# Regrouping the PSUM banks of the convolution, transpose and low-rank products in a raw-semaphore fused conv and LoRA-FFN kernel

A Trainium2 kernel in raw Bass, reviewed for correctness before it was run.

## The reference

~~~python
import numpy as np
import jax
import jax.numpy as jnp
def _softmax(x, axis=-1):
    return jax.nn.softmax(x, axis=axis)
def _gelu(x):
    return jax.nn.gelu(x, approximate=True)
def _silu(x):
    return jax.nn.silu(x)
def _sigmoid(x):
    return jax.nn.sigmoid(x)
def _layernorm(x, axis=-1, eps=1e-05):
    m = jnp.mean(x, axis=axis, keepdims=True)
    v = jnp.var(x, axis=axis, keepdims=True)
    return (x - m) / jnp.sqrt(v + eps)
def _scatter_add(tgt, idx, src, axis=0):
    return tgt.at[idx].add(src)
def _segment_sum(src, seg, n):
    return jax.ops.segment_sum(src, seg, n)
kernel_name = 'mk_adaln_ffn_d1_seqx_r2_ff45a4'
def setup_inputs(seed: int=0):
    np.random.seed(seed)
    _w = jnp.asarray
    def _rec_inputs():
        import jax
        import jax.numpy as jnp
        _rk = jax.random.key(seed)
        x = -0.000125 + 0.9999 * jax.random.normal(jax.random.fold_in(_rk, 1), (32, 128, 2048), jnp.float32)
        _lenS = 128 - jax.random.randint(jax.random.fold_in(_rk, 7), (32,), 0, max(1, 128 // 4) + 1, jnp.int32)
        _lenS2 = 128 - jax.random.randint(jax.random.fold_in(_rk, 8), (32,), 0, max(1, 128 // 4) + 1, jnp.int32)
        cond_128 = 0.0061147 + 1.02565 * jax.random.normal(jax.random.fold_in(_rk, 11), (32, 128), jnp.float32)
        fside_S_0 = -0.022604 + 0.987366 * jax.random.normal(jax.random.fold_in(_rk, 12), (128,), jnp.float32)
        return (x, cond_128, fside_S_0)
    x, cond_128, fside_S_0 = _rec_inputs()
    def _L0_cond_setup():
        import jax, jax.numpy as jnp
        import numpy as np
        from jax import lax
        N, C_IN, L = (32, 128, 2048)
        C_OUT, K, GROUPS = (128, 9, 4)
        C_DIM, PAD, STRIDE = (128, 4, 1)
        key = jax.random.key(seed)
        k1, k2, k3, k4, k5 = jax.random.split(key, 5)
        x = jax.random.normal(k1, (N, C_IN, L), dtype=jnp.float32)
        c = jax.random.normal(k2, (N, C_DIM), dtype=jnp.float32)
        weight = jax.random.normal(k3, (C_OUT, C_IN // GROUPS, K), dtype=jnp.float32)
        c_weight = jax.random.normal(k4, (C_OUT, C_DIM), dtype=jnp.float32)
        bias = jax.random.normal(k5, (C_OUT,), dtype=jnp.float32)
        return {'x': x, 'c': c, 'weight': weight, 'c_weight': c_weight, 'bias': bias}
    _L0_cond_all = _L0_cond_setup()
    _L0_cond_in = {k: v for k, v in _L0_cond_all.items() if k in ('weight', 'c_weight')}
    del _L0_cond_all
    def _L0_ffn_setup():
        import jax, jax.numpy as jnp
        import numpy as np
        B, T, D_IN, D_OUT = (8, 1024, 2048, 2048)
        N_LORAS, RANK = (16, 32)
        SCALING = 1.0
        key = jax.random.key(seed)
        ks = jax.random.split(key, 8)
        std = 1.0 / D_IN ** 0.5
        x = jax.random.normal(ks[0], (B, T, D_IN), dtype=jnp.float32)
        idx = jax.random.randint(ks[1], (B,), 0, N_LORAS)
        gate = jax.nn.one_hot(idx, N_LORAS, dtype=jnp.float32)
        kernel = jax.random.normal(ks[2], (D_IN, D_OUT), dtype=jnp.float32) * std
        bias = jnp.zeros((D_OUT,), dtype=jnp.float32)
        lora_A = jax.random.normal(ks[3], (N_LORAS, RANK, D_IN), dtype=jnp.float32) * std
        lora_B = jax.random.normal(ks[4], (N_LORAS, D_OUT, RANK), dtype=jnp.float32) * 0.01
        lora_A_shared = jax.random.normal(ks[5], (RANK, D_IN), dtype=jnp.float32) * std
        lora_B_shared = jax.random.normal(ks[6], (D_OUT, RANK), dtype=jnp.float32) * 0.01
        return {'x': x, 'gate': gate, 'kernel': kernel, 'bias': bias, 'lora_A': lora_A, 'lora_B': lora_B, 'lora_A_shared': lora_A_shared, 'lora_B_shared': lora_B_shared}
    _L0_ffn_all = _L0_ffn_setup()
    _L0_ffn_in = {k: v for k, v in _L0_ffn_all.items() if k in ('gate', 'kernel', 'bias', 'lora_A', 'lora_B', 'lora_A_shared', 'lora_B_shared')}
    del _L0_ffn_all
    return {'x': x, 'cond_128': cond_128, 'fside_S_0': fside_S_0, 'L0_cond_weight': _L0_cond_in['weight'], 'L0_cond_c_weight': _L0_cond_in['c_weight'], 'L0_ffn_gate': _L0_ffn_in['gate'], 'L0_ffn_kernel': _L0_ffn_in['kernel'], 'L0_ffn_bias': _L0_ffn_in['bias'], 'L0_ffn_lora_A': _L0_ffn_in['lora_A'], 'L0_ffn_lora_B': _L0_ffn_in['lora_B'], 'L0_ffn_lora_A_shared': _L0_ffn_in['lora_A_shared'], 'L0_ffn_lora_B_shared': _L0_ffn_in['lora_B_shared']}
def reference(x, cond_128, fside_S_0, L0_cond_weight, L0_cond_c_weight, L0_ffn_gate, L0_ffn_kernel, L0_ffn_bias, L0_ffn_lora_A, L0_ffn_lora_B, L0_ffn_lora_A_shared, L0_ffn_lora_B_shared):
    import jax
    import jax.numpy as jnp
    def _L0_cond_ref(x, c, weight, c_weight, bias):
        import jax, jax.numpy as jnp
        import numpy as np
        from jax import lax
        N, C_IN, L = (32, 128, 2048)
        C_OUT, K, GROUPS = (128, 9, 4)
        C_DIM, PAD, STRIDE = (128, 4, 1)
        out = lax.conv_general_dilated(x, weight, window_strides=(STRIDE,), padding=[(PAD, PAD)], dimension_numbers=('NCH', 'OIH', 'NCH'), feature_group_count=GROUPS)
        ctx = jnp.einsum('nd,od->no', c, c_weight)
        out = out + ctx[:, :, None] + bias[None, :, None]
        return out
    def _L0_ffn_ref(x, gate, kernel, bias, lora_A, lora_B, lora_A_shared, lora_B_shared):
        import jax, jax.numpy as jnp
        import numpy as np
        B, T, D_IN, D_OUT = (8, 1024, 2048, 2048)
        N_LORAS, RANK = (16, 32)
        SCALING = 1.0
        base_out = jnp.matmul(x, kernel) + bias
        b = gate.shape[0]
        x_flat = x.reshape(b, -1, x.shape[-1])
        A_eff = jnp.einsum('bn,nri->bri', gate, lora_A)
        B_eff = jnp.einsum('bn,nor->bor', gate, lora_B)
        Ax = jnp.einsum('bri,bti->btr', A_eff, x_flat)
        delta_flat = jnp.einsum('bor,btr->bto', B_eff, Ax)
        Ax_s = jnp.einsum('ri,bti->btr', lora_A_shared, x_flat)
        delta_flat = delta_flat + jnp.einsum('or,btr->bto', lora_B_shared, Ax_s)
        delta = delta_flat.reshape(x.shape[:-1] + (kernel.shape[-1],))
        return base_out + (SCALING * delta).astype(base_out.dtype)
    x = x + _L0_ffn_ref(_L0_cond_ref(x, cond_128, L0_cond_weight, L0_cond_c_weight, fside_S_0), L0_ffn_gate, L0_ffn_kernel, L0_ffn_bias, L0_ffn_lora_A, L0_ffn_lora_B, L0_ffn_lora_A_shared, L0_ffn_lora_B_shared)
    return x
_drawn_inputs = setup_inputs
def setup_inputs(seed=0):
    import zlib
    import numpy as np
    out = dict(_drawn_inputs(seed))
    spreads = {'L0_ffn_bias': (0.0, 0.8)}
    factors = {}
    for name, (base, spread) in spreads.items():
        noise = np.random.default_rng([zlib.crc32(name.encode()), seed]).standard_normal(out[name].shape)
        drawn = base * np.exp(spread * noise) if base else spread * noise
        out[name] = jnp.asarray(drawn.astype(out[name].dtype))
    for name, factor in factors.items():
        out[name] = (out[name] * factor).astype(out[name].dtype)
    return out
~~~

## The kernel before

This version failed with a data race:

~~~text
PsumBankConflict: PSUM bank conflict (core 0): Activation READ(cps) and the earlier PE WRITE(cps) both use PSUM bank 4, partitions 0-31, and nothing orders them: the earlier instruction is PE instruction #287 and engine Activation is only synchronized with PE instructions through #278. Two engines may not access one 2048-byte PSUM bank within the same 32-partition quadrant at the same time, reads included and whether or not their bytes overlap (here partitions 0-127 on PE and 0-127 on Activation): the bank is one single-ported RAM per partition and the hardware does not arbitrate. On trn2 the NEFF runs to completion and NRT reports TRAINIUM_NC_ERROR_TYPE_PSUM_COLLISION (NRT_EXEC_COMPLETED_WITH_ERR, code 1004), a colliding read can return corrupted data and a colliding Activation or DVE write is mostly dropped; measured for every pairing of a PE write, an Activation read or write and a DVE read or write in one block, clean across quadrants and across banks. Order the two with a semaphore wait, or put them on different banks. (neuron-cc's scheduler fences such pairs, in a pass concourse does not run; Tile serializes the accesses to each PSUM bank.)
Prior Instruction I-2040 :  PE Matmult out=[dt.float32@cps_set:[[2048, 128], [1, 256]]] in=[dt.float32r@x_hi_set+2:[[1032, 128], [1, 256]], dt.float32r@cw_lo_set+1024:[[1536, 128], [1, 128]]] start_tensor_calc=False stop_tensor_calc=True tile_size=(128, 128) tile_position=(0, 0) 
[cut]
~~~

~~~python
from contextlib import ExitStack
import concourse.bass as bass
from concourse import mybir
F32 = mybir.dt.float32
F32R = mybir.dt.float32r
ALU = mybir.AluOpType
AX_X = mybir.AxisListType.X
P = 128
NS, CH, L = 32, 128, 2048
GR, TAPS, PAD = 4, 9, 4
GC = CH // GR
S4 = 4
HALF = L // 2
NQ = HALF // S4
QC = NQ // P
NCH = HALF // P
XW = HALF + PAD
XQ = NQ + 2
MB = L // 512
NB, RANK, NL = 8, 32, 16
SPB = NS // NB
R2 = 2 * RANK
TILES = 2 * NS
def build(nc, x, cond, conv_bias, conv_w, c_weight, gate, W, ffn_bias, lora_A, lora_B, lora_As, lora_Bs, out):
    mixed_A = nc.dram_tensor("mixed_A", (2, P, NCH, NB * RANK), F32, kind="Internal").ap()
    shared_A = nc.dram_tensor("shared_A", (P, 2 * NCH, RANK), F32, kind="Internal").ap()
    mixed_B = nc.dram_tensor("mixed_B", (NB * RANK, L), F32, kind="Internal").ap()
    shared_B = nc.dram_tensor("shared_B", (RANK, L), F32, kind="Internal").ap()
    partial_ax = nc.dram_tensor("partial_ax", (NS, R2, P), F32, kind="Internal").ap()
    with ExitStack() as ctx:
        def sb(name, shape, dt=F32):
            return ctx.enter_context(nc.sbuf_tensor(name, shape, dt))
        def sem(name):
            return ctx.enter_context(nc.semaphore(name))
        w_hi = sb("w_hi", [P, NCH, L], F32R)
        w_lo = sb("w_lo", [P, NCH, L], F32R)
        y_t = sb("y_t", [P, NCH, 2, P], F32R)
        stage = sb("stage", [P, 2, L])
        x_raw = sb("x_raw", [P, 4, XW])
        cv_xq = sb("cv_xq", [P, GR * NQ + GR * XQ])
        x_hi = sb("x_hi", [P, GR, XQ], F32R)
        x_lo = sb("x_lo", [P, GR, XQ], F32R)
        cw_hi = sb("cw_hi", [P, 3, GR, P], F32R)
        cw_lo = sb("cw_lo", [P, 3, GR, P], F32R)
        b_mat = sb("b_mat", [P, L])
        w_raw = sb("w_raw", [P, L])
        a_raw = sb("a_raw", [P, NCH, R2])
        a_parts = sb("a_parts", [P, NCH, 2 * R2], F32R)
        ident = sb("ident", [P, P])
        ax_tmp = sb("ax_tmp", [R2, 2 * P])
        ax = sb("ax", [P, P])
        ax_prev = sb("ax_prev", [R2, P])
        ctx_bias = sb("ctx_bias", [P, NS, GR])
        bias_col = sb("bias_col", [P, GR])
        gate_sb = sb("gate_sb", [NB, NL])
        rep = sb("rep", [P, RANK])
        gate_col = sb("gate_col", [P, NL // 4 * NB])
        acc = ctx.enter_context(nc.psum_tensor("acc", [P, MB, 512], F32))
        cps = ctx.enter_context(nc.psum_tensor("cps", [P, GR, 512], F32))
        conv_out = cv_xq[:, 0:GR * NQ].rearrange("p (g q) -> p g q", g=GR)
        x_quads = cv_xq[:, GR * NQ:].rearrange("p (g q) -> p g q", g=GR)
        w_stage = [w_raw, b_mat]
        x_flat = x_raw[:].rearrange("p s w -> p (s w)")
        y_f32 = y_t[:].bitcast(F32)
        y_hi_out = y_t[:, :, 0, :].rearrange("p k (g o) -> p g k o", g=GR)
        y_lo_out = y_t[:, :, 1, :].rearrange("p k (g o) -> p g k o", g=GR)
        y_hi_in = y_f32[:, :, 0, :].rearrange("p k (g o) -> p g k o", g=GR)
        turned = cps[:, :, NQ:2 * NQ].rearrange("p g (k o) -> p g k o", o=GC)
        W_v = W.rearrange("(h c q s) m -> h c s q m", h=2, c=QC, s=S4)
        wpad = cv_xq[:, 0:15 * GC].rearrange("p (k i) -> p k i", i=GC)
        cwT4 = cv_xq[:, 480:992]
        condT = cv_xq[:, 992:1024]
        bt = cv_xq[:, 0:1024]
        a_stage = cv_xq[:, 0:1024]
        G = cv_xq[:, 1024:2048]
        wraw = b_mat[:, 0:GC * TAPS].rearrange("p (i k) -> p k i", k=TAPS)
        cw_raw = b_mat[:, 288:416]
        cond_raw = b_mat[0:NS, 416:544]
        gate_exp = a_raw[0:NB].rearrange("p a b -> p (a b)")
        b_stage = a_raw[:].rearrange("p a b -> p (a b)")
        loraA_buf = [stage[:, 0, :], stage[:, 1, :], x_flat[:, 0:2048], x_flat[:, 2048:4096]]
        loraB_buf = [loraA_buf[1], loraA_buf[2], loraA_buf[3], loraA_buf[0]]
        As_raw = stage[0:RANK, 0, :]
        Bs_raw = stage[:, 1, 0:512]
        Bs_out = stage[:, 1, 512:1024]
        as_stage = cv_xq[:, 0:512]
        small_in = sem("small_in")
        la_raw_in = [sem(f"la_raw_in{i}") for i in range(4)]
        lb_raw_in = [sem(f"lb_raw_in{i}") for i in range(4)]
        as_raw_in = sem("as_raw_in")
        bs_raw_in = sem("bs_raw_in")
        id_ready = sem("id_ready")
        wpad_zero = sem("wpad_zero")
        wpad_ready = sem("wpad_ready")
        gexp_ready = sem("gexp_ready")
        rep_ready = sem("rep_ready")
        cwt_done = sem("cwt_done")
        ctxt_done = sem("ctxt_done")
        ctxt_ready = sem("ctxt_ready")
        gcol_done = sem("gcol_done")
        gcol_ready = sem("gcol_ready")
        ctx_done = sem("ctx_done")
        ctx_ready = sem("ctx_ready")
        g_ready = sem("g_ready")
        cw_hi_ready = sem("cw_hi_ready")
        cw_lo_ready = sem("cw_lo_ready")
        amix_done = sem("amix_done")
        amix_copied = sem("amix_copied")
        amix_out = sem("amix_out")
        as_done = sem("as_done")
        as_copied = sem("as_copied")
        as_out = sem("as_out")
        bt_done = sem("bt_done")
        bt_ready = sem("bt_ready")
        bmix_done = sem("bmix_done")
        bmix_copied = sem("bmix_copied")
        bmix_out = sem("bmix_out")
        bs_done = sem("bs_done")
        bs_copied = sem("bs_copied")
        bs_out = sem("bs_out")
        edge_zero = sem("edge_zero")
        w_in = [sem("w_in0"), sem("w_in1")]
        w_hi_ready = sem("w_hi_ready")
        w_lo_ready = sem("w_lo_ready")
        w_chunk_used = sem("w_chunk_used")
        x_in = [sem(f"x_in{i}") for i in range(4)]
        xq_act = sem("xq_act")
        xq_dve = sem("xq_dve")
        x_hi_ready = sem("x_hi_ready")
        x_lo_ready = sem("x_lo_ready")
        conv_done = sem("conv_done")
        conv_copied = sem("conv_copied")
        turn_done = sem("turn_done")
        y_hi_ready = sem("y_hi_ready")
        y_lo_ready = sem("y_lo_ready")
        a_in = sem("a_in")
        as_in = sem("as_in")
        a_hi_ready = sem("a_hi_ready")
        a_lo_ready = sem("a_lo_ready")
        ax_done = sem("ax_done")
        ax_upper = sem("ax_upper")
        ax_sum = sem("ax_sum")
        ax_ready = sem("ax_ready")
        ax_stored = sem("ax_stored")
        axp_in = sem("axp_in")
        bs_in = sem("bs_in")
        b_in = sem("b_in")
        ffn_done = sem("ffn_done")
        out_dve = sem("out_dve")
        out_act = sem("out_act")
        stored = [sem("stored0"), sem("stored1")]
        part_in = [sem("part_in0"), sem("part_in1")]
        pre_added = sem("pre_added")
        def phases(eng, step):
            for ph in range(2):
                with eng.Fori(0, NB - 1) as i:
                    for j in range(SPB):
                        step(i, ph, j)
                for j in range(SPB):
                    step(NB - 1, ph, j)
        def load_x(eng, n, ph, slot):
            src = x[n][:, 0:XW] if ph == 0 else x[n][:, L - XW:L]
            eng.dma_start(x_raw[:, slot, :], src).then_inc(x_in[slot], 16)
        block = ctx.enter_context(nc.Block())
        @block.sync
        def _(sp):
            sp.dma_start(b_mat[:, 0:GC * TAPS], conv_w.rearrange("o i k -> o (i k)")).then_inc(small_in, 16)
            sp.dma_start(cw_raw, c_weight).then_inc(small_in, 16)
            sp.dma_start(cond_raw, cond).then_inc(small_in, 16)
            sp.dma_start(gate_sb[:], gate).then_inc(small_in, 16)
            with nc.allow_non_contiguous_dma(reason="128 bias values, one per partition"):
                for s in range(S4):
                    sp.dma_start(bias_col[s * GC:(s + 1) * GC, :],
                                 conv_bias.rearrange("(g o) -> o g", g=GR)).then_inc(small_in, 16)
            for k in range(4):
                sp.dma_start(loraA_buf[k], lora_A[4 * k:4 * k + 4].rearrange("n r l -> (n r) l")).then_inc(la_raw_in[k], 16)
            for k in range(4):
                sp.wait_ge(amix_copied, k + 1)
                sp.dma_start(mixed_A[k // 2, :, 4 * (k % 2):4 * (k % 2) + 4, :],
                             a_stage.rearrange("p (k n) -> p k n", k=4)).then_inc(amix_out, 16)
                if k == 3:
                    sp.dma_start(As_raw, lora_As).then_inc(as_raw_in, 16)
            def load_lora_B(k):
                for m in range(4):
                    sp.dma_start(loraB_buf[k][:, 512 * m:512 * m + 512].rearrange("p (n r) -> p n r", r=RANK),
                                 lora_B[:, (4 * k + m) * P:(4 * k + m + 1) * P, :].rearrange("n p r -> p n r")
                                 ).then_inc(lb_raw_in[k], 16)
            for k in range(3):
                load_lora_B(k)
            sp.wait_ge(as_done, 1)
            load_lora_B(3)
            sp.wait_ge(as_copied, 1)
            sp.dma_start(shared_A, as_stage.rearrange("p (k r) -> p k r", r=RANK)).then_inc(as_out, 16)
            for k in range(8):
                sp.wait_ge(bmix_copied, k + 1)
                sp.dma_start(mixed_B.rearrange("(t p) m -> p t m", p=P)[:, :, 256 * k:256 * k + 256],
                             b_stage.rearrange("p (t m) -> p t m", t=2)).then_inc(bmix_out, 16)
                if k == 1:
                    sp.dma_start(Bs_raw.rearrange("p (k r) -> p k r", r=RANK),
                                 lora_Bs.rearrange("(k p) r -> p k r", p=P)).then_inc(bs_raw_in, 16)
                if k == 3:
                    load_x(sp, 0, 0, 0)
                if k == 5:
                    load_x(sp, 1, 0, 1)
                    load_x(sp, 2, 0, 2)
            sp.wait_ge(bs_copied, 1)
            for k in range(4):
                sp.dma_start(shared_B.rearrange("r (j k m) -> k r j m", k=4, m=P)[k],
                             Bs_out[k * RANK:(k + 1) * RANK].rearrange("r (j m) -> r j m", m=P)).then_inc(bs_out, 16)
            sp.wait_ge(amix_out, 64)
            sp.wait_ge(as_out, 16)
            sp.wait_ge(bmix_out, 128)
            sp.dma_start(a_raw[:, :, RANK:R2], shared_A[:, 0:NCH, :]).then_inc(as_in, 16)
            sp.dma_start(a_raw[:, :, 0:RANK], mixed_A[0, :, :, 0:RANK]).then_inc(a_in, 16)
            def step(i, ph, j):
                t = 32 * ph + 4 * i + j
                n = 4 * i + j
                last = type(i) is int
                if ph == 1 and not (last and j == 3):
                    sp.wait_ge(stored[(j + 1) % 2], 16 * (16 * ph + 2 * i + (j + 1) // 2))
                sp.wait_ge(out_dve, t)
                if not (last and j >= 1):
                    load_x(sp, n + 3, ph, (j + 3) % 4)
                elif ph == 0:
                    load_x(sp, j - 1, 1, (j + 3) % 4)
                if ph == 0:
                    sp.wait_ge(ax_ready, t + 1)
                    sp.dma_start(partial_ax[n], ax[0:R2, :]).then_inc(ax_stored, 16)
                elif not (last and j == 3):
                    sp.wait_ge(ax_ready, t + 1)
                    sp.dma_start(ax_prev[:], partial_ax[n + 1]).then_inc(axp_in, 16)
                    sp.dma_start(stage[:, (j + 1) % 2, :], out[n + 1]).then_inc(part_in[(j + 1) % 2], 16)
                if ph == 1 and j == 0:
                    sp.dma_start(b_mat[0:RANK, :], mixed_B.rearrange("(b r) m -> b r m", r=RANK)[i]).then_inc(b_in, 16)
                if j == 0 and not (last and ph == 1):
                    sp.wait_ge(a_lo_ready, 8 * ph + i + 1)
                    if last:
                        sp.dma_start(a_raw[:, :, RANK:R2], shared_A[:, NCH:2 * NCH, :]).then_inc(as_in, 16)
                        sp.dma_start(a_raw[:, :, 0:RANK], mixed_A[1, :, :, 0:RANK]).then_inc(a_in, 16)
                    else:
                        sp.dma_start(a_raw[:, :, 0:RANK],
                                     mixed_A[ph].rearrange("p k (b r) -> b p k r", r=RANK)[i + 1]).then_inc(a_in, 16)
                sp.wait_ge(out_dve, t + 1)
                if ph == 0:
                    sp.wait_ge(out_act, t + 1)
                sp.dma_start(out[n], stage[:, j % 2, :]).then_inc(stored[j % 2], 16)
                if ph == 0 and last and j == 3:
                    sp.wait_ge(stored[0], 16 * 16)
                    sp.dma_start(stage[:, 0, :], out[0]).then_inc(part_in[0], 16)
                    sp.wait_ge(ax_stored, 16 * NS)
                    sp.dma_start(ax_prev[:], partial_ax[0]).then_inc(axp_in, 16)
                    sp.wait_ge(w_lo_ready, 2 * NCH)
                    sp.wait_ge(bs_out, 64)
                    sp.dma_start(b_mat[RANK:R2, :], shared_B).then_inc(bs_in, 16)
                    sp.dma_start(b_mat[R2:R2 + 1, :], ffn_bias.rearrange("(a m) -> a m", a=1)).then_inc(bs_in, 16)
            phases(sp, step)
            sp.wait_ge(stored[0], 16 * NS)
            sp.wait_ge(stored[1], 16 * NS)
        @block.gpsimd
        def _(pool):
            nc.gpsimd.memset(ident[:], 0.0).then_inc(id_ready, 1)
            pool.wait_ge(id_ready, 1)
            nc.gpsimd.affine_select(out=ident[:], in_=ident[:], compare_op=ALU.not_equal, fill=1.0, base=0,
                                    pattern=[[-1, P]], channel_multiplier=1).then_inc(id_ready, 1)
            pool.wait_ge(id_ready, 2)
            nc.gpsimd.memset(ax[R2:R2 + 1, :], 1.0).then_inc(id_ready, 1)
            pool.wait_ge(id_ready, 3)
            def step(i, ph, j):
                t = 4 * i + j
                pool.wait_ge(x_in[j], 16 * (8 + i + 1))
                pool.wait_ge(part_in[j % 2], 16 * (2 * i + j // 2 + 1))
                nc.gpsimd.tensor_tensor(stage[:, j % 2, HALF:L], stage[:, j % 2, HALF:L],
                                        x_raw[:, j, PAD:XW], ALU.add).then_inc(pre_added, 1)
            with pool.Fori(0, NB) as i:
                for j in range(SPB):
                    step(i, 1, j)
        @block.scalar
        def _(act):
            def load_w(k):
                if k >= 2:
                    act.wait_ge(w_lo_ready, k - 1)
                act.dma_start(w_stage[k % 2][:], W_v[k // NCH, k % NCH // S4, k % S4]).then_inc(w_in[k % 2], 16)
            def split_w(k):
                act.wait_ge(w_in[k % 2], 16 * (k // 2 + 1))
                if k == 2 * NCH - 1:
                    act.wait_ge(ffn_done, NS)
                elif k >= NCH:
                    act.wait_ge(w_chunk_used, k % NCH + 1)
                nc.scalar.copy(w_hi[:, k % NCH, :], w_stage[k % 2][:]).then_inc(w_hi_ready, 1)
            def x_rearrange(slot, in_value, t_plus_1, ph, first=False):
                act.wait_ge(x_in[slot], in_value)
                if not first:
                    act.wait_ge(x_lo_ready, t_plus_1 - 1)
                else:
                    act.wait_ge(edge_zero, 1)
                for g in range(2):
                    for r in range(S4):
                        ins = nc.scalar.copy(x_quads[r * GC:(r + 1) * GC, g, 1 - ph:1 - ph + NQ + 1],
                                             x_raw[g * GC:(g + 1) * GC, slot, r:XW:S4])
                ins.then_inc(xq_act, 1)
            def x_split(t_plus_1, first=False):
                act.wait_ge(xq_act, t_plus_1)
                act.wait_ge(xq_dve, t_plus_1)
                if not first:
                    act.wait_ge(conv_done, t_plus_1 - 1)
                nc.scalar.copy(x_hi[:], x_quads).then_inc(x_hi_ready, 1)
            def y_split(t_plus_1):
                act.wait_ge(turn_done, t_plus_1)
                nc.scalar.copy(y_hi_out, turned).then_inc(y_hi_ready, 1)
            def a_split(k_plus_1, as_value):
                act.wait_ge(a_in, 16 * k_plus_1)
                act.wait_ge(as_in, as_value)
                nc.scalar.copy(a_parts[:, :, 0:R2], a_raw[:]).then_inc(a_hi_ready, 1)
            load_w(0)
            act.wait_ge(cwt_done, 1)
            for d in range(3):
                ins = nc.scalar.copy(cw_hi[:, d].rearrange("p g (s o) -> p s g o", s=S4),
                                     cps[:, d, :].rearrange("p (s g o) -> p s g o", s=S4, g=GR))
            ins.then_inc(cw_hi_ready, 1)
            act.wait_ge(ctxt_done, 1)
            load_w(1)
            for k in range(NCH):
                split_w(k)
                if k + 2 < NCH:
                    load_w(k + 2)
            for k in range(8):
                act.wait_ge(bt_done, k + 1)
                if k == 0:
                    act.wait_ge(amix_out, 64)
                    act.wait_ge(as_out, 16)
                else:
                    act.wait_ge(bmix_done, k)
                nc.scalar.copy(bt, acc[:, 0:2, :].rearrange("p a n -> p (a n)")).then_inc(bt_ready, 1)
            x_rearrange(0, 16, 1, 0, first=True)
            x_split(1, first=True)
            x_rearrange(1, 16, 2, 0)
            x_split(2)
            y_split(1)
            a_split(1, 16)
            def step(i, ph, j):
                t = 32 * ph + 4 * i + j
                last = type(i) is int
                act.wait_ge(ax_done, t + 1)
                act.wait_ge(ax_ready, t)
                nc.scalar.copy(ax_tmp[:], cps[R2:P, 0, NQ:2 * NQ]).then_inc(ax_upper, 1)
                if ph == 0 and last and j == 2:
                    load_w(NCH)
                    load_w(NCH + 1)
                more = not (ph == 1 and last)
                if more or j < 2:
                    nph = 1 if last and j >= 2 else ph
                    x_rearrange((j + 2) % 4, 16 * (8 * ph + i + (j + 2) // 4 + 1), t + 3, nph)
                    x_split(t + 3)
                if j == 3 and more:
                    a_split(8 * ph + i + 2, 32 if last or ph == 1 else 16)
                if ph == 0 and last and j == 3:
                    for k in range(NCH, 2 * NCH):
                        split_w(k)
                        if k + 2 < 2 * NCH:
                            load_w(k + 2)
                if ph == 0:
                    act.wait_ge(ffn_done, t + 1)
                    act.wait_ge(stored[j % 2], 16 * (2 * i + j // 2))
                    nc.scalar.copy(stage[:, j % 2, HALF:L], acc[:, 2:4, :].rearrange("p a n -> p (a n)")
                                   ).then_inc(out_act, 1)
                if more or j < 3:
                    y_split(t + 2)
            phases(act, step)
        @block.vector
        def _(dve):
            V = nc.vector
            def split_w(k):
                dve.wait_ge(w_hi_ready, k + 1)
                V.tensor_tensor(w_lo[:, k % NCH, :], w_stage[k % 2][:], w_hi[:, k % NCH, :].bitcast(F32),
                                ALU.subtract).then_inc(w_lo_ready, 1)
            def x_rearrange(slot, in_value, t_plus_1, ph, first=False):
                dve.wait_ge(x_in[slot], in_value)
                if not first:
                    dve.wait_ge(x_hi_ready, t_plus_1 - 1)
                    dve.wait_ge(x_lo_ready, t_plus_1 - 1)
                for g in range(2, GR):
                    for r in range(S4):
                        ins = V.tensor_copy(x_quads[r * GC:(r + 1) * GC, g, 1 - ph:1 - ph + NQ + 1],
                                            x_raw[g * GC:(g + 1) * GC, slot, r:XW:S4])
                ins.then_inc(xq_dve, 1)
            def x_split(t_plus_1):
                dve.wait_ge(xq_dve, t_plus_1)
                dve.wait_ge(x_hi_ready, t_plus_1)
                V.tensor_tensor(x_lo[:], x_quads, x_hi[:].bitcast(F32), ALU.subtract).then_inc(x_lo_ready, 1)
            def conv_copy(n, t_plus_1):
                dve.wait_ge(conv_done, t_plus_1)
                bias = ctx_bias[:, n, :].unsqueeze(2).to_broadcast([P, GR, NQ])
                V.tensor_tensor(conv_out, cps[:, :, 0:NQ], bias, ALU.add).then_inc(conv_copied, 1)
            def y_split(t_plus_1):
                dve.wait_ge(y_hi_ready, t_plus_1)
                V.tensor_tensor(y_lo_out, turned, y_hi_in, ALU.subtract).then_inc(y_lo_ready, 1)
            def a_split(k_plus_1):
                dve.wait_ge(a_hi_ready, k_plus_1)
                V.tensor_tensor(a_parts[:, :, R2:2 * R2], a_raw[:], a_parts[:, :, 0:R2].bitcast(F32),
                                ALU.subtract).then_inc(a_lo_ready, 1)
            V.memset(wpad, 0.0).then_inc(wpad_zero, 1)
            dve.wait_ge(small_in, 16 * 8)
            dve.wait_ge(wpad_zero, 1)
            V.tensor_copy(wpad[:, 3:3 + TAPS, :], wraw).then_inc(wpad_ready, 1)
            V.tensor_copy(gate_exp.rearrange("b (n r) -> b n r", r=RANK),
                          gate_sb[:].unsqueeze(2).to_broadcast([NB, NL, RANK])).then_inc(gexp_ready, 1)
            dve.wait_ge(id_ready, 2)
            V.tensor_reduce(rep[:], ident[:].rearrange("p (a r) -> p r a", r=RANK), AX_X, ALU.add).then_inc(rep_ready, 1)
            dve.wait_ge(ctxt_done, 1)
            V.tensor_copy(cwT4.rearrange("p (g s o) -> p g s o", g=GR, s=S4),
                          acc[:, 0, 0:CH].rearrange("p (g o) -> p g o", g=GR).unsqueeze(2).to_broadcast([P, GR, S4, GC])
                          ).then_inc(ctxt_ready, 1)
            V.tensor_copy(condT, acc[:, 0, CH:CH + NS]).then_inc(ctxt_ready, 1)
            dve.wait_ge(gcol_done, 1)
            V.tensor_copy(gate_col[:], acc[:, 1, 0:32]).then_inc(gcol_ready, 1)
            dve.wait_ge(gcol_ready, 1)
            dve.wait_ge(rep_ready, 1)
            V.tensor_tensor(G.rearrange("p (c r) -> p c r", r=RANK),
                            gate_col[:].unsqueeze(2).to_broadcast([P, 32, RANK]),
                            rep[:].unsqueeze(1).to_broadcast([P, 32, RANK]), ALU.mult).then_inc(g_ready, 1)
            dve.wait_ge(ctx_done, 1)
            V.tensor_tensor(ctx_bias[:].rearrange("p n g -> p g n"),
                            acc[:, 2, 0:P].rearrange("p (g n) -> p g n", g=GR),
                            bias_col[:].unsqueeze(2).to_broadcast([P, GR, NS]), ALU.add).then_inc(ctx_ready, 1)
            dve.wait_ge(cw_hi_ready, 1)
            for d in range(3):
                ins = V.tensor_tensor(cw_lo[:, d].rearrange("p g (s o) -> p s g o", s=S4),
                                      cps[:, d, :].rearrange("p (s g o) -> p s g o", s=S4, g=GR),
                                      cw_hi[:, d].bitcast(F32).rearrange("p g (s o) -> p s g o", s=S4), ALU.subtract)
            ins.then_inc(cw_lo_ready, 1)
            for k in range(4):
                split_w(k)
            for k in range(4):
                dve.wait_ge(amix_done, k + 1)
                if k:
                    dve.wait_ge(amix_out, 16 * k)
                else:
                    dve.wait_ge(ctx_done, 1)
                V.tensor_copy(a_stage, cps[:, 2 * (k % 2):2 * (k % 2) + 2, :].rearrange("p a n -> p (a n)")
                              ).then_inc(amix_copied, 1)
                split_w(4 + k)
            dve.wait_ge(as_done, 1)
            dve.wait_ge(amix_out, 64)
            V.tensor_copy(as_stage, acc[:, 3, :]).then_inc(as_copied, 1)
            for k in range(8):
                dve.wait_ge(bmix_done, k + 1)
                if k:
                    dve.wait_ge(bmix_out, 16 * k)
                V.tensor_copy(b_stage, cps[:, k % 2, :]).then_inc(bmix_copied, 1)
            dve.wait_ge(bs_done, 1)
            V.tensor_copy(Bs_out, acc[:, 2, :]).then_inc(bs_copied, 1)
            V.memset(x_quads[:, :, 0:1], 0.0).then_inc(edge_zero, 1)
            x_rearrange(0, 16, 1, 0, first=True)
            dve.wait_ge(edge_zero, 1)
            x_split(1)
            x_rearrange(1, 16, 2, 0)
            dve.wait_ge(conv_done, 1)
            x_split(2)
            conv_copy(0, 1)
            y_split(1)
            a_split(1)
            def step(i, ph, j):
                t = 32 * ph + 4 * i + j
                n = 4 * i + j
                last = type(i) is int
                more = not (ph == 1 and last)
                if more or j < 3:
                    conv_copy((n + 1) if not (last and j == 3) else 0, t + 2)
                dve.wait_ge(ax_upper, t + 1)
                V.tensor_tensor(ax_tmp[:], cps[0:R2, 0, NQ:2 * NQ], ax_tmp[:], ALU.add).then_inc(ax_sum, 1)
                dve.wait_ge(ax_sum, t + 1 if ph == 0 else NS + 2 * n + 1)
                if ph == 0:
                    dve.wait_ge(ax_stored, 16 * t)
                    V.tensor_tensor(ax[0:R2, :], ax_tmp[:, 0:P], ax_tmp[:, P:2 * P], ALU.add).then_inc(ax_ready, 1)
                else:
                    V.tensor_tensor(ax_tmp[:, 0:P], ax_tmp[:, 0:P], ax_tmp[:, P:2 * P], ALU.add).then_inc(ax_sum, 1)
                    dve.wait_ge(axp_in, 16 * (4 * i + j + 1))
                    dve.wait_ge(ax_stored, 16 * NS)
                    dve.wait_ge(ax_sum, NS + 2 * (4 * i + j) + 2)
                    V.tensor_tensor(ax[0:R2, :], ax_tmp[:, 0:P], ax_prev[:], ALU.add).then_inc(ax_ready, 1)
                if more or j < 2:
                    nph = 1 if last and j >= 2 else ph
                    if ph == 0 and last and j == 2:
                        dve.wait_ge(x_hi_ready, t + 2)
                        dve.wait_ge(x_lo_ready, t + 2)
                        V.memset(x_quads[:, :, XQ - 1:XQ], 0.0).then_inc(edge_zero, 1)
                    x_rearrange((j + 2) % 4, 16 * (8 * ph + i + (j + 2) // 4 + 1), t + 3, nph)
                    if ph == 0 and last and j == 2:
                        dve.wait_ge(edge_zero, 2)
                    x_split(t + 3)
                if j == 3 and more:
                    a_split(8 * ph + i + 2)
                if ph == 0 and last and j == 3:
                    for k in range(NCH, 2 * NCH):
                        split_w(k)
                dve.wait_ge(ffn_done, t + 1)
                if ph == 0:
                    dve.wait_ge(stored[j % 2], 16 * (2 * i + j // 2))
                    V.tensor_tensor(stage[:, j % 2, 0:HALF], acc[:, 0:2, :].rearrange("p a n -> p (a n)"),
                                    x_raw[:, j, 0:HALF], ALU.add).then_inc(out_dve, 1)
                else:
                    dve.wait_ge(pre_added, 4 * i + j + 1)
                    V.tensor_tensor(stage[:, j % 2, :], acc[:].rearrange("p a n -> p (a n)"), stage[:, j % 2, :],
                                    ALU.add).then_inc(out_dve, 1)
                if more or j < 3:
                    y_split(t + 2)
            phases(dve, step)
        @block.tensor
        def _(pe):
            T = nc.tensor
            def conv(t_plus_1):
                pe.wait_ge(x_lo_ready, t_plus_1)
                for g in range(GR):
                    n = 0
                    for d in range(3):
                        for wt, xt in ((cw_hi, x_hi), (cw_hi, x_lo), (cw_lo, x_hi)):
                            ins = T.matmul(cps[:, g, 0:NQ], wt[:, d, g, :], xt[:, g, d:d + NQ],
                                           start=(n == 0), stop=(n == 8))
                            n += 1
                ins.then_inc(conv_done, 1)
            def turn(t_plus_1):
                pe.wait_ge(conv_copied, t_plus_1)
                for g in range(GR):
                    for c in range(QC):
                        ins = T.transpose(cps[:, g, NQ + c * P:NQ + (c + 1) * P], conv_out[:, g, c * P:(c + 1) * P],
                                          ident[:])
                ins.then_inc(turn_done, 1)
            pe.wait_ge(id_ready, 2)
            pe.wait_ge(wpad_ready, 1)
            wp = wpad.rearrange("p k i -> p (k i)")
            for d in range(3):
                for s in range(S4):
                    k0 = (4 * d + 3 - s) * GC
                    ins = T.transpose(cps[:, d, s * P:(s + 1) * P], wp[:, k0:k0 + P], ident[:])
            ins.then_inc(cwt_done, 1)
            pe.wait_ge(small_in, 16 * 8)
            T.transpose(acc[:, 0, 0:CH], cw_raw, ident[:])
            T.transpose(acc[:, 0, CH:CH + NS], cond_raw, ident[0:NS, 0:NS]).then_inc(ctxt_done, 1)
            pe.wait_ge(gexp_ready, 1)
            for k in range(4):
                ins = T.matmul(acc[:, 1, k * NB:(k + 1) * NB], gate_exp[:, k * P:(k + 1) * P], ident[0:NB, 0:NB],
                               start=True, stop=True)
            ins.then_inc(gcol_done, 1)
            pe.wait_ge(ctxt_ready, 2)
            for g in range(GR):
                ins = T.matmul(acc[:, 2, g * NS:(g + 1) * NS], cwT4[:, g * P:(g + 1) * P], condT, start=True, stop=True)
            ins.then_inc(ctx_done, 1)
            pe.wait_ge(g_ready, 1)
            pe.wait_ge(cw_lo_ready, 1)
            for k in range(4):
                pe.wait_ge(la_raw_in[k], 16)
            for k in range(4):
                if k >= 2:
                    pe.wait_ge(amix_copied, k - 1)
                for c in range(4):
                    ch = 4 * k + c
                    l0 = ch // S4 * 512 + ch % S4
                    dst = cps[:, 2 * (k % 2) + c // 2, (c % 2) * 256:(c % 2) * 256 + 256]
                    for b in range(4):
                        ins = T.matmul(dst, loraA_buf[b][:, l0:l0 + 509:S4], G[:, b * 256:(b + 1) * 256],
                                       start=(b == 0), stop=(b == 3))
                ins.then_inc(amix_done, 1)
            pe.wait_ge(as_raw_in, 16)
            for ch in range(2 * NCH):
                l0 = ch // S4 * 512 + ch % S4
                ins = T.transpose(acc[:, 3, ch * RANK:(ch + 1) * RANK], As_raw[:, l0:l0 + 509:S4], ident[0:RANK, 0:RANK])
            ins.then_inc(as_done, 1)
            pe.wait_ge(amix_copied, 4)
            for k in range(8):
                pe.wait_ge(lb_raw_in[k // 2], 64)
                if k:
                    pe.wait_ge(bt_ready, k)
                else:
                    pe.wait_ge(gcol_ready, 1)
                for b in range(4):
                    for m in range(2):
                        raw = loraB_buf[k // 2][:, (2 * (k % 2) + m) * 512 + b * P:(2 * (k % 2) + m) * 512 + (b + 1) * P]
                        col = b * 256 + m * P
                        ins = T.transpose(acc[:, col // 512, col % 512:col % 512 + P], raw, ident[:])
                ins.then_inc(bt_done, 1)
                pe.wait_ge(bt_ready, k + 1)
                if k >= 2:
                    pe.wait_ge(bmix_copied, k - 1)
                for h in range(2):
                    for b in range(4):
                        ins = T.matmul(cps[:, k % 2, h * 256:(h + 1) * 256], G[:, b * 256 + h * P:b * 256 + (h + 1) * P],
                                       bt[:, b * 256:(b + 1) * 256], start=(b == 0), stop=(b == 3))
                ins.then_inc(bmix_done, 1)
            pe.wait_ge(bs_raw_in, 16)
            for k in range(4):
                ins = T.transpose(acc[:, 2, k * P:(k + 1) * P], Bs_raw[:, k * P:(k + 1) * P], ident[:])
            ins.then_inc(bs_done, 1)
            pe.wait_ge(bmix_copied, 8)
            conv(1)
            turn(1)
            conv(2)
            def step(i, ph, j):
                t = 32 * ph + 4 * i + j
                last = type(i) is int
                more = not (ph == 1 and last)
                if j == 0:
                    pe.wait_ge(a_lo_ready, 8 * ph + i + 1)
                pe.wait_ge(y_lo_ready, t + 1)
                for ch in range(NCH):
                    ins = T.matmul(cps[:, 0, NQ:2 * NQ], a_parts[:, ch, :], y_t[:, ch].rearrange("p h r -> p (h r)"),
                                   start=(ch == 0), stop=(ch == NCH - 1))
                ins.then_inc(ax_done, 1)
                pe.wait_ge(out_dve, t)
                if ph == 0:
                    pe.wait_ge(out_act, t)
                elif j == 0:
                    pe.wait_ge(out_act, NS)
                for ch in range(NCH):
                    if j == 0:
                        pe.wait_ge(w_lo_ready, NCH * ph + ch + 1)
                    for part, wt in ((0, w_hi), (0, w_lo), (1, w_hi)):
                        for m in range(MB):
                            ins = T.matmul(acc[:, m, :], y_t[:, ch, part, :], wt[:, ch, m * 512:(m + 1) * 512],
                                           start=(ch == 0 and part == 0 and wt is w_hi),
                                           stop=(ph == 0 and ch == NCH - 1 and part == 1))
                    if ph == 0 and last and j == 3:
                        if ch < NCH - 1:
                            ins.then_inc(w_chunk_used, 1)
                if ph == 0:
                    ins.then_inc(ffn_done, 1)
                else:
                    pe.wait_ge(ax_ready, t + 1)
                    if j == 0:
                        pe.wait_ge(bs_in, 32)
                        pe.wait_ge(b_in, 16 * (i + 1))
                    for m in range(MB):
                        ins = T.matmul(acc[:, m, :], ax[0:R2 + 1, :], b_mat[0:R2 + 1, m * 512:(m + 1) * 512],
                                       start=False, stop=True)
                    ins.then_inc(ffn_done, 1)
                if more or j < 3:
                    pe.wait_ge(ax_ready, t + 1)
                    turn(t + 2)
                if more or j < 2:
                    conv(t + 3)
            phases(pe, step)
INPUTS = ["x", "cond_128", "fside_S_0", "L0_cond_weight", "L0_cond_c_weight", "L0_ffn_gate", "L0_ffn_kernel",
          "L0_ffn_bias", "L0_ffn_lora_A", "L0_ffn_lora_B", "L0_ffn_lora_A_shared", "L0_ffn_lora_B_shared"]
def kernel(**inputs):
    import numpy as np
    import concourse.bacc as bacc
    from concourse.bass_utils import run_bass_kernel_spmd
    nc = bacc.Bacc("TRN2", target_bir_lowering=False, num_devices=1, dynamic_dma_scratch_size=1024)
    arrays, aps = {}, []
    for name in INPUTS:
        a = np.ascontiguousarray(inputs[name])
        arrays[f"in_{name}"] = a
        aps.append(nc.dram_tensor(f"in_{name}", a.shape, mybir.dt.from_np(a.dtype), kind="ExternalInput").ap())
    out = nc.dram_tensor("out", (NS, CH, L), F32, kind="ExternalOutput").ap()
    build(nc, *aps, out)
    r = run_bass_kernel_spmd(nc, [arrays], core_ids=[0])
    return r.results[0]["out"]
~~~

## The change

The kernel runs a grouped convolution, a 2048-wide FFN with mixed and shared LoRA terms, and a residual add over 32 samples in two half-length phases, with hand-placed semaphores. This version gives each kind of product its own PSUM banks. The convolution writes the first two banks of `cps` through `conv_ps`. The transposes use the last two through `turn_ps`, with the low-rank product `ax_ps` in the first of those. The tensor engine can then run the next sample's convolution while ScalarE and VectorE still read the turned tile.

~~~diff
--- before.py
+++ after.py
@@ -55,18 +55,21 @@
         gate_sb = sb("gate_sb", [NB, NL])
         rep = sb("rep", [P, RANK])
         gate_col = sb("gate_col", [P, NL // 4 * NB])
         acc = ctx.enter_context(nc.psum_tensor("acc", [P, MB, 512], F32))
-        cps = ctx.enter_context(nc.psum_tensor("cps", [P, GR, 512], F32))
+        cps = ctx.enter_context(nc.psum_tensor("cps", [P, 4, 512], F32))
         conv_out = cv_xq[:, 0:GR * NQ].rearrange("p (g q) -> p g q", g=GR)
         x_quads = cv_xq[:, GR * NQ:].rearrange("p (g q) -> p g q", g=GR)
         w_stage = [w_raw, b_mat]
         x_flat = x_raw[:].rearrange("p s w -> p (s w)")
         y_f32 = y_t[:].bitcast(F32)
         y_hi_out = y_t[:, :, 0, :].rearrange("p k (g o) -> p g k o", g=GR)
         y_lo_out = y_t[:, :, 1, :].rearrange("p k (g o) -> p g k o", g=GR)
         y_hi_in = y_f32[:, :, 0, :].rearrange("p k (g o) -> p g k o", g=GR)
-        turned = cps[:, :, NQ:2 * NQ].rearrange("p g (k o) -> p g k o", o=GC)
+        conv_ps = cps[:, 0:2, :].rearrange("p a (g q) -> p (a g) q", q=NQ)
+        turn_ps = cps[:, 2:4, :].rearrange("p a (g k) -> p (a g) k", k=NQ)
+        turned = turn_ps.rearrange("p g (k o) -> p g k o", o=GC)
+        ax_ps = cps[:, 2, 0:2 * P]
         W_v = W.rearrange("(h c q s) m -> h c s q m", h=2, c=QC, s=S4)
         wpad = cv_xq[:, 0:15 * GC].rearrange("p (k i) -> p k i", i=GC)
         cwT4 = cv_xq[:, 480:992]
         condT = cv_xq[:, 992:1024]
@@ -341,9 +344,9 @@
                 t = 32 * ph + 4 * i + j
                 last = type(i) is int
                 act.wait_ge(ax_done, t + 1)
                 act.wait_ge(ax_ready, t)
-                nc.scalar.copy(ax_tmp[:], cps[R2:P, 0, NQ:2 * NQ]).then_inc(ax_upper, 1)
+                nc.scalar.copy(ax_tmp[:], ax_ps[R2:P, :]).then_inc(ax_upper, 1)
                 if ph == 0 and last and j == 2:
                     load_w(NCH)
                     load_w(NCH + 1)
                 more = not (ph == 1 and last)
@@ -389,9 +392,9 @@
                 V.tensor_tensor(x_lo[:], x_quads, x_hi[:].bitcast(F32), ALU.subtract).then_inc(x_lo_ready, 1)
             def conv_copy(n, t_plus_1):
                 dve.wait_ge(conv_done, t_plus_1)
                 bias = ctx_bias[:, n, :].unsqueeze(2).to_broadcast([P, GR, NQ])
-                V.tensor_tensor(conv_out, cps[:, :, 0:NQ], bias, ALU.add).then_inc(conv_copied, 1)
+                V.tensor_tensor(conv_out, conv_ps, bias, ALU.add).then_inc(conv_copied, 1)
             def y_split(t_plus_1):
                 dve.wait_ge(y_hi_ready, t_plus_1)
                 V.tensor_tensor(y_lo_out, turned, y_hi_in, ALU.subtract).then_inc(y_lo_ready, 1)
             def a_split(k_plus_1):
@@ -466,9 +469,9 @@
                 more = not (ph == 1 and last)
                 if more or j < 3:
                     conv_copy((n + 1) if not (last and j == 3) else 0, t + 2)
                 dve.wait_ge(ax_upper, t + 1)
-                V.tensor_tensor(ax_tmp[:], cps[0:R2, 0, NQ:2 * NQ], ax_tmp[:], ALU.add).then_inc(ax_sum, 1)
+                V.tensor_tensor(ax_tmp[:], ax_ps[0:R2, :], ax_tmp[:], ALU.add).then_inc(ax_sum, 1)
                 dve.wait_ge(ax_sum, t + 1 if ph == 0 else NS + 2 * n + 1)
                 if ph == 0:
                     dve.wait_ge(ax_stored, 16 * t)
                     V.tensor_tensor(ax[0:R2, :], ax_tmp[:, 0:P], ax_tmp[:, P:2 * P], ALU.add).then_inc(ax_ready, 1)
@@ -513,17 +516,17 @@
                 for g in range(GR):
                     n = 0
                     for d in range(3):
                         for wt, xt in ((cw_hi, x_hi), (cw_hi, x_lo), (cw_lo, x_hi)):
-                            ins = T.matmul(cps[:, g, 0:NQ], wt[:, d, g, :], xt[:, g, d:d + NQ],
+                            ins = T.matmul(conv_ps[:, g, :], wt[:, d, g, :], xt[:, g, d:d + NQ],
                                            start=(n == 0), stop=(n == 8))
                             n += 1
                 ins.then_inc(conv_done, 1)
             def turn(t_plus_1):
                 pe.wait_ge(conv_copied, t_plus_1)
                 for g in range(GR):
                     for c in range(QC):
-                        ins = T.transpose(cps[:, g, NQ + c * P:NQ + (c + 1) * P], conv_out[:, g, c * P:(c + 1) * P],
+                        ins = T.transpose(turn_ps[:, g, c * P:(c + 1) * P], conv_out[:, g, c * P:(c + 1) * P],
                                           ident[:])
                 ins.then_inc(turn_done, 1)
             pe.wait_ge(id_ready, 2)
             pe.wait_ge(wpad_ready, 1)
@@ -601,9 +604,9 @@
                 if j == 0:
                     pe.wait_ge(a_lo_ready, 8 * ph + i + 1)
                 pe.wait_ge(y_lo_ready, t + 1)
                 for ch in range(NCH):
-                    ins = T.matmul(cps[:, 0, NQ:2 * NQ], a_parts[:, ch, :], y_t[:, ch].rearrange("p h r -> p (h r)"),
+                    ins = T.matmul(ax_ps, a_parts[:, ch, :], y_t[:, ch].rearrange("p h r -> p (h r)"),
                                    start=(ch == 0), stop=(ch == NCH - 1))
                 ins.then_inc(ax_done, 1)
                 pe.wait_ge(out_dve, t)
                 if ph == 0:
~~~

## The check

The check is the build for the chip, then a run in the instruction-level simulator with its race detector on. The run must end, and the outputs must be finite and agree with the reference within bounds. The ways it can end:

A. it passes
B. a data race: two accesses to the same memory (SBUF, PSUM or DRAM) that nothing orders, a PSUM bank conflict among them
C. a semaphore race: a wait that different increments can meet, or an increment or clear that is not ordered with a wait and can change what the wait sees
D. deadlock or hang: instructions wait on each other for ever, whether the build finds the cycle, the simulator stops, or the run times out
E. NaN or inf turns up in an output or on the way
F. wrong values: finite, but they differ from the reference by more than the check allows
G. a read of memory that was never written or still holds another tile's data, or an access out of bounds
H. the build refuses the kernel: no space, an operand or instruction that the hardware rules do not allow, or a check of the builder such as low-precision accumulation
I. the chip stops the program with an error

## The review, before the run

**Bank arithmetic.** `acc` holds banks 0–3 and `cps` banks 4–7. With NQ = 256, `conv_ps` is banks 4–5, `turn_ps` is 6–7, and `ax_ps` is bank 6, columns 0–255. Both rearranges merge strides 512 and 256 into 4 × 256, which is legal.

**Banks 4–5: safe.** `conv(t+3)` follows `turn(t+2)` on PE, and that waits `conv_copied`. The reported pair, `conv(2)` against ScalarE's `y_split(1)`, is now on different banks. VectorE's `conv_copy` no longer shares a bank with the ax matmuls.

**Banks 6–7: safe.**
- The ax matmuls wait `y_lo_ready, t + 1`, which covers both engines' reads of `turned`.
- The two reads of `ax_ps` are chained by `ax_upper`.
- `turn(t+2)` waits `ax_ready, t + 1`.

**Written bits: safe.** Two convolution groups share a bank, but each finishes its nine matmuls before the next `start`. The PSUM page of the Trainium skill says `first_mm` clears bits and not data.

**acc: safe.** PE waits `out_dve, t`, plus `out_act, t` in phase 0 and `out_act, NS` on entering phase 1.

**Counts: safe.**
- `x_in[slot]` reaches 16·(8·ph+i+1).
- `stored` waits 16·(2i+j//2) before reuse.
- `a_in` reaches 16·9 at the phase change, and `ax_sum` reaches NS+2n+2.
- `w_chunk_used` covers chunks 8–14, and `ffn_done, NS` covers the last.
- The end trips agree: `conv(64)` at t=61 and `turn(64)` at t=62. No wait cycle was found.

**SBUF in the steady loop: safe.** `x_quads`, `x_hi`, `x_lo`, `conv_out`, `y_t`, `a_parts`, `ax_tmp` and the `b_mat` reload are all ordered. The edge memset at t=30 waits for both splits of 32.

The earlier run stopped around `conv(2)`, so the loop body is unproven. Two pairs there have no closing line.

**1. `stage[:, 1, 512:1024]`, least trusted.**
- `Bs_out` is this slice. SP issues four DMAs that read it, with `.then_inc(bs_out, 16)`.
- The only wait is `sp.wait_ge(bs_out, 64)`, at the end of phase 0 (t=31).
- At t=1 VectorE writes `stage[:, j % 2, 0:HALF]` with j=1, columns 0–1023 of the same half.
- Its guard is `dve.wait_ge(stored[j % 2], 16 * (2 * i + j // 2))`, which is 0 for i=0, j=1. `ffn_done` carries nothing from `bs_out`.
- VectorE also waits on later SP loads (`x_in[3]`, and `a_in` through ScalarE). The skill's DMA page says completion is not FIFO per issuing engine, so a later load landing does not show that these reads ended.
- This is an unordered write after read. The prologue guards the same pattern elsewhere: `act.wait_ge(as_out, 16)` before `bt` reuses `as_stage`.

**2. The ones row `ax[R2:R2 + 1, :]`.**
- GpSimd writes it and raises `id_ready` to 3. Only GpSimd waits for 3; PE and VectorE wait for 2.
- PE first reads `ax[0:R2 + 1, :]` at t=32, after `ax_ready`, `bs_in` and `b_in`. None of these descends from GpSimd.
- `pre_added` reaches PE only through increments that VectorE makes after its wait for it (`out_dve` is the first), so the row is ordered from t=33 on and not at t=32.
- The memset finished long before in time, but no semaphore says so.

**Numerics and layout: safe.** Taps `4d+3+r-s` span 0–14. Chunk order matches `W_v`. The hi/lo products cover the needed terms. The bias enters once, through row 64 in phase 1.

Both pairs are harmless in real time. A happens-before detector should still report them, the `stage` pair first. The main way to a pass is a detector that treats one queue's DMAs as ordered and credits the later `id_ready` increment.

Chances: A 0.23, B 0.66, C 0.02, D 0.02, E 0.01, F 0.03, G 0.01, H 0.01, I 0.01.
Forecast: B

## The result

The version failed with a data race.

~~~text
RaceCondition: Single-core race (core 0)
READ(ax) without proper synchronization with prior op WRITE(ax) which is Pool instruction #8, but this READ is only synchronized with Pool instructions through #7.
Prior Instruction I-448 :  PL Memset wait:S[id_ready]>=2 out=[dt.float32@ax_set+8192:[[128, 1], [1, 128]]] mode=Const constant=1065353216  update:S[id_ready]++1
Current Instruction I-3477 :  PE Matmult wait:S[b_in]>=R[PE_tmp_3474] out=[dt.float32@acc_set:[[2048, 128], [1, 512]]] in=[dt.float32@b_mat_set:[[2048, 65], [1, 512]], dt.float32@ax_set:[[128, 65], [1, 128]]] start_tensor_calc=False stop_tensor_calc=True tile_size=(128, 128) tile_position=(0, 0) 
~~~

## The repair

A later version passed the same check. Against the failing version:

~~~diff
--- before.py
+++ after.py
@@ -528,7 +528,7 @@
                         ins = T.transpose(turn_ps[:, g, c * P:(c + 1) * P], conv_out[:, g, c * P:(c + 1) * P],
                                           ident[:])
                 ins.then_inc(turn_done, 1)
-            pe.wait_ge(id_ready, 2)
+            pe.wait_ge(id_ready, 3)
             pe.wait_ge(wpad_ready, 1)
             wp = wpad.rearrange("p k i -> p (k i)")
             for d in range(3):
~~~

## Why

**The fault.** GpSimd's prologue raises `id_ready` three times. The memset of `ident` takes it to 1 and the `affine_select` takes it to 2. `nc.gpsimd.memset(ax[R2:R2 + 1, :], 1.0).then_inc(id_ready, 1)` takes it to 3. That last instruction writes the row of ones by which phase 1 adds the FFN bias.

The tensor engine has a single wait on this semaphore, `pe.wait_ge(id_ready, 2)`. It covers the identity matrix and stops one increment short of the ones row. VectorE also waits for 2. Only GpSimd waits for 3.

**How the message arises.** The prior instruction is a Pool memset to `ax_set+8192`. With 128 columns per row, that is row 64, which is `R2`. Its constant 1065353216 is the bit pattern of 1.0.

The current instruction is a matmul with `ax_set:[[128, 65], [1, 128]]` and 65 rows of `b_mat`, so it reads `ax[0:R2 + 1, :]`. It carries the wait on `b_in`, which stands under `if j == 0`, and it writes `acc` from offset 0, so m = 0.

The trip can be counted out. In the trip t = 32, PE's waits before this read are `a_lo_ready`, `y_lo_ready`, `out_dve`, `out_act`, `w_lo_ready`, `ax_ready`, `bs_in` and `b_in`.
- At t = 32, `out_dve` needs 32, which phase 0 alone supplies. In phase 0, and in t = 32 up to its `ax_ready`, VectorE waits for nothing from GpSimd beyond `id_ready` 2. ScalarE has no wait on a GpSimd semaphore.
- SP issues the `bs_in` and `b_in` loads without waiting on GpSimd.
- From t = 33 on, `out_dve` reaches 33 only after VectorE has waited for `pre_added`. GpSimd raises `pre_added` after its own wait for `id_ready` 3.

So the read at t = 32 is the first of the ones row and the only one among the trips that nothing orders. This fits "only synchronized with Pool instructions through #7" against writer #8.

**Relation to the change.** The wait, the memset and the matmul are the same in both versions. The bank regrouping did not create this race. The earlier run stopped on a PSUM bank conflict; this run got past it and reached phase 1, where the older omission appeared. The lines for `conv_ps`, `turn_ps`, `turned` and `ax_ps` have nothing to do with it.

**The repair.** Its only line makes the PE wait `pe.wait_ge(id_ready, 3)`. PE's matmuls start in program order and the wait is the first instruction of its block, so every later matmul is ordered after the memset. This is a real cure, because the wait is on the writer's own completion increment. It adds no wait cycle, since GpSimd reaches 3 waiting only on its own increments. VectorE may stay at 2: it reads `ident` and writes `ax[0:R2, :]`, and never touches row 64 of `ax`.

**The `Bs_out` pair.** The review's other suspect, the reads of `Bs_out` against VectorE's write of `stage[:, 1, 0:HALF]`, was not reported. The repaired version passed with those lines unchanged. The runs do not show by which path the detector accepts that pair.

## On a chip

Harm is unlikely: the memset is the third compute instruction of GpSimd's prologue, while the read comes after all 32 trips of phase 0, though no semaphore enforces that gap. If the memset were late, the low-rank and bias matmuls of t = 32 would use stale bytes in place of the ones. This rests on the code alone; no chip run is shown.

## The review in hindsight

The letter was right, and the review named the exact pair. The deciding step was comparing the count GpSimd raises with the counts others wait for: "Only GpSimd waits for 3; PE and VectorE wait for 2." It then followed `pre_added` through `out_dve` to t = 33, which isolates t = 32.

The ranking was wrong. The review said a detector "should still report them, the `stage` pair first", and called that slice least trusted. It rested on completion being "not FIFO per issuing engine" and did not go on to the engine counts.

The code offers an ordering argument. The `a_raw` load is issued on SP after the four `Bs_out` DMAs. ScalarE waits for its `a_in`, and VectorE waits for ScalarE's `a_hi_ready`, before the loop starts. The outer dimensions are 32 rows and 128 partitions, both multiples of 16, so by the rule for engine counts both transfers should use all 16 engines. The Trainium skill's page "DMA: Bandwidth & Descriptors" says that within one engine's queue a later completion guarantees that earlier descriptors have finished reading. On that argument the reads are over before VectorE writes; a wait on `bs_out` would not depend on the engine counts. Whether the simulator reasons this way is not shown, but it raised no objection there.

## What to carry to other kernels

When several initialisations share one counting semaphore, list what each count stands for, and check that every consumer waits for the count of the data it reads, not just the first item it needs. Follow a constant written once in the prologue to its first reader, even if that reader comes much later: the detector asks for a semaphore path, and elapsed time gives none. After a repair lets a run go further, review the code beyond the old stopping point as unproven.
